# A change to a kernel

A Trainium2 kernel in raw Bass. Each change is traced through the code before it is run; then its result is given, and at the end why.

## The kernel

This version passes the check below.

~~~python
import numpy as np
import concourse.bass as bass
from concourse import mybir
P = 128
class Batch:
    def __init__(self, reg, offset):
        self.reg, self.offset = reg, offset
    def index(self):
        return self.reg + self.offset
    def count(self, per_batch, extra):
        return self.reg * per_batch + (self.offset * per_batch + extra)
def build(nc, xT, x, lang, expert, a_w1, a_b1, a_w2, a_b2, a_gamma, a_beta,
          m_w1, m_b1, m_w2, m_b2, m_we, m_be, out):
    f32, f32r, i32 = mybir.dt.float32, mybir.dt.float32r, mybir.dt.int32
    ALU, ACT = mybir.AluOpType, mybir.ActivationFunctionType
    EPS = 1e-5
    BATCHES, TOK, D = x.shape
    HID = m_b1.shape[0] * m_b1.shape[1]
    SHARED, PART = m_w2.shape[1], m_we.shape[-1]
    LANGS, EXPERTS = a_w1.shape[0], m_we.shape[0]
    KC = D // P
    TT = TOK // P
    HC = HID // P
    LAG = 2
    PAIRS = HC // 2
    def sb(name, shape, dt=f32):
        return nc.alloc_sbuf_tensor(name, shape, dt)
    w1_hi, w1_lo = (sb(f"w1_{h}", [P, HC, KC, P], f32r) for h in ("hi", "lo"))
    w2_hi, w2_lo = (sb(f"w2_{h}", [P, HC, D], f32r) for h in ("hi", "lo"))
    x1T_hi, x1T_lo = (sb(f"x1T_{h}", [P, KC, TOK], f32r) for h in ("hi", "lo"))
    g_raw = sb("g_raw", [P, 2, TOK])
    g_hi, g_lo = (sb(f"g_{h}", [P, 2, TOK], f32r) for h in ("hi", "lo"))
    x1 = sb("x1", [P, TT, D])
    resid = sb("resid", [P, TT, D])
    expert_raw = sb("expert_raw", [P, 2, 2, PART])
    m_bias = sb("m_bias", [P, D])
    m_b1_sb = sb("m_b1_sb", [P, HC])
    xT_raw = sb("xT_raw", [P, 2, TOK])
    xT_hi, xT_lo = (sb(f"xT_{h}", [P, 2, TOK], f32r) for h in ("hi", "lo"))
    x_sb = sb("x_sb", [P, TT, D])
    u = sb("u", [P, 2, D])
    a_w_raw = sb("a_w_raw", [P, 2, D])
    aw1_hi, aw1_lo = (sb(f"aw1_{h}", [P, KC, P], f32r) for h in ("hi", "lo"))
    aw2_hi, aw2_lo = (sb(f"aw2_{h}", [P, D], f32r) for h in ("hi", "lo"))
    h0_raw = xT_raw[:, 0, :]
    h0_hi, h0_lo = (sb(f"h0_{h}", [P, TOK], f32r) for h in ("hi", "lo"))
    b2_bc, gamma_bc, beta_bc = (sb(n, [P, D]) for n in ("b2_bc", "gamma_bc", "beta_bc"))
    a_b1_sb = sb("a_b1_sb", [P, 1])
    stats = sb("stats", [P, 6])
    mean_var = sb("mean_var", [P, 2, 2])
    var_eps = sb("var_eps", [P, 2])
    rstd = sb("rstd", [P, 2])
    spare = sb("spare", [P, 1])
    ones = sb("ones", [P, 1, 1])
    minus_half = sb("minus_half", [P, 1])
    ident = sb("ident", [P, P])
    w_raw = resid
    up = [nc.alloc_psum_tensor(f"up{n}", [P, TOK], f32) for n in range(2)]
    down = [nc.alloc_psum_tensor(f"down{t}", [P, D], f32) for t in range(TT)]
    aux = [nc.alloc_psum_tensor(f"aux{n}", [P, TOK], f32) for n in range(2)]
    def sem(name):
        return nc.alloc_semaphore(name)
    in_xT = [sem(f"in_xT{n}") for n in range(2)]
    in_x = [sem(f"in_x{t}") for t in range(TT)]
    in_aw = [sem(f"in_aw{n}") for n in range(2)]
    in_vec, in_b1, in_mb, in_const = sem("in_vec"), sem("in_b1"), sem("in_mb"), sem("in_const")
    in_e = [sem(f"in_e{n}") for n in range(2)]
    in_w = [sem(f"in_w{n}") for n in range(4)]
    out_done = [sem(f"out_done{t}") for t in range(TT)]
    pe_up, pe_down, pe_y = sem("pe_up"), sem("pe_down"), sem("pe_y")
    pe_a1, pe_a2, pe_tr = sem("pe_a1"), sem("pe_a2"), sem("pe_tr")
    act_g, act_ghi, act_xhi = sem("act_g"), sem("act_ghi"), sem("act_xhi")
    act_h0, act_h0hi, act_x1hi = sem("act_h0"), sem("act_h0hi"), sem("act_x1hi")
    dve_glo, dve_xlo, dve_h0lo, dve_x1lo = sem("dve_glo"), sem("dve_xlo"), sem("dve_h0lo"), sem("dve_x1lo")
    dve_u, dve_st, dve_mv, dve_var, dve_nrm, dve_out = (
        sem(n) for n in ("dve_u", "dve_st", "dve_mv", "dve_var", "dve_nrm", "dve_out"))
    pool_c, pool_ident, pool_aw, pool_awh = sem("pool_c"), sem("pool_ident"), sem("pool_aw"), sem("pool_awh")
    pool_xb, pool_rstd, pool_gm, pool_x1, pool_res = (
        sem(n) for n in ("pool_xb", "pool_rstd", "pool_gm", "pool_x1", "pool_res"))
    pool_eh, pool_e, pool_wh, pool_w = sem("pool_eh"), sem("pool_e"), sem("pool_wh"), sem("pool_w")
    def raw(ap):
        return ap.bitcast(f32)
    def three_passes(eng, bank, a_hi, a_lo, b_hi, b_lo, first, last):
        eng.matmul(bank, a_hi, b_hi, start=first, stop=False)
        eng.matmul(bank, a_hi, b_lo, start=False, stop=False)
        return eng.matmul(bank, a_lo, b_hi, start=False, stop=last)
    def pe_up_step(eng, i, j):
        if j >= 2:
            eng.wait_ge(act_g, i.count(HC, j - 1))
        eng.wait_ge(pool_w, 2 * j + 1)
        for k in range(KC):
            if j == 0:
                eng.wait_ge(dve_x1lo, i.count(KC, k + 1))
            last = three_passes(eng, up[j % 2][:, :], w1_hi[:, j, k, :], w1_lo[:, j, k, :],
                                x1T_hi[:, k, :], x1T_lo[:, k, :], k == 0, k == KC - 1)
        last.then_inc(pe_up, 1)
    def pe_down_step(eng, i, j):
        if j == 0:
            eng.wait_ge(dve_out, i.count(TT, 0))
        eng.wait_ge(pool_w, 2 * j + 2)
        if j % 2 == 0:
            eng.wait_ge(pool_e, i.count(PAIRS, j // 2 + 1))
        eng.wait_ge(dve_glo, i.count(HC, j + 1))
        for t in range(TT):
            s = slice(t * P, (t + 1) * P)
            last = three_passes(eng, down[t][:, :], g_hi[:, j % 2, s], g_lo[:, j % 2, s],
                                w2_hi[:, j, :], w2_lo[:, j, :], j == 0, j == HC - 1)
            if j == HC - 1:
                last.then_inc(pe_y, 1)
            elif t == TT - 1:
                last.then_inc(pe_down, 1)
    def pe_adapter_up(eng, m, k):
        if k == 0:
            eng.wait_ge(pool_aw, m.count(2, 1))
        eng.wait_ge(dve_xlo, m.count(KC, k + 1))
        three_passes(eng, aux[0][:, :], aw1_hi[:, k, :], aw1_lo[:, k, :], xT_hi[:, k % 2, :],
                     xT_lo[:, k % 2, :], k == 0, k == KC - 1).then_inc(pe_a1, 1)
    def pe_adapter_down(eng, m, t):
        if t == 0:
            eng.wait_ge(pool_aw, m.count(2, 2))
            eng.wait_ge(dve_h0lo, m.count(1, 1))
        if t >= 2:
            eng.wait_ge(dve_u, m.count(TT, t - 1))
        s = slice(t * P, (t + 1) * P)
        three_passes(eng, aux[(t + 1) % 2][:, :], h0_hi[:, s], h0_lo[:, s],
                     aw2_hi[:, :], aw2_lo[:, :], True, True).then_inc(pe_a2, 1)
    def pe_transpose(eng, m, c):
        if c == 0:
            eng.wait_ge(pool_x1, m.count(TT, TT))
        if c >= 2:
            eng.wait_ge(dve_x1lo, m.count(KC, c - 1))
        for t in range(TT):
            last = eng.transpose(aux[(c + 1) % 2][:, t * P:(t + 1) * P],
                                 x1[:, t, c * P:(c + 1) * P], ident[:, :])
        last.then_inc(pe_tr, 1)
    def act_gelu(eng, i, j):
        eng.wait_ge(pe_up, i.count(HC, j + 1))
        eng.wait_ge(dve_glo, i.count(HC, max(j - 1, 0)))
        eng.activation(g_raw[:, j % 2, :], up[j % 2][:, :], ACT.Gelu,
                       bias=m_b1_sb[:, j:j + 1]).then_inc(act_g, 1)
    def act_gelu_hi(eng, i, j):
        eng.wait_ge(act_g, i.count(HC, j + 1))
        if j >= 2:
            eng.wait_ge(pe_down, i.count(HC - 1, j - 1))
        else:
            eng.wait_ge(pe_y, i.count(TT, 0))
        eng.copy(g_hi[:, j % 2, :], g_raw[:, j % 2, :]).then_inc(act_ghi, 1)
    def act_xT_hi(eng, m, k):
        eng.wait_ge(in_xT[k % 2], m.count(16 * KC // 2, 16 * (k // 2 + 1)))
        eng.wait_ge(pe_a1, m.count(KC, max(k - 1, 0)))
        eng.copy(xT_hi[:, k % 2, :], xT_raw[:, k % 2, :]).then_inc(act_xhi, 1)
    def act_relu(eng, m):
        eng.wait_ge(pe_a1, m.count(KC, KC))
        eng.wait_ge(dve_xlo, m.count(KC, KC))
        eng.wait_ge(in_b1, m.count(16, 16))
        eng.activation(h0_raw, aux[0][:, :], ACT.Relu, bias=a_b1_sb[:, 0:1]).then_inc(act_h0, 1)
        eng.wait_ge(act_h0, m.count(1, 1))
        eng.wait_ge(pe_a2, m.count(TT, 0))
        eng.copy(h0_hi[:, :], h0_raw).then_inc(act_h0hi, 1)
    def act_x1T_hi(eng, m, c):
        eng.wait_ge(pe_tr, m.count(KC, c + 1))
        eng.wait_ge(pe_up, m.count(HC, 0))
        eng.copy(x1T_hi[:, c, :], aux[(c + 1) % 2][:, :]).then_inc(act_x1hi, 1)
    def dve_gelu_lo(eng, i, j):
        eng.wait_ge(act_ghi, i.count(HC, j + 1))
        eng.tensor_tensor(g_lo[:, j % 2, :], g_raw[:, j % 2, :], raw(g_hi[:, j % 2, :]),
                          ALU.subtract).then_inc(dve_glo, 1)
    def dve_xT_lo(eng, m, k):
        eng.wait_ge(act_xhi, m.count(KC, k + 1))
        eng.tensor_tensor(xT_lo[:, k % 2, :], xT_raw[:, k % 2, :], raw(xT_hi[:, k % 2, :]),
                          ALU.subtract).then_inc(dve_xlo, 1)
    def dve_relu_lo(eng, m):
        eng.wait_ge(act_h0hi, m.count(1, 1))
        eng.tensor_tensor(h0_lo[:, :], h0_raw, raw(h0_hi[:, :]), ALU.subtract).then_inc(dve_h0lo, 1)
    def dve_x1T_lo(eng, m, c):
        eng.wait_ge(act_x1hi, m.count(KC, c + 1))
        eng.tensor_tensor(x1T_lo[:, c, :], aux[(c + 1) % 2][:, :], raw(x1T_hi[:, c, :]),
                          ALU.subtract).then_inc(dve_x1lo, 1)
    def dve_moments(eng, m, t):
        s = t % 2
        eng.wait_ge(pe_a2, m.count(TT, t + 1))
        eng.wait_ge(pool_xb, m.count(2 * TT, 2 * t + 1))
        eng.tensor_tensor(u[:, s, :], aux[(t + 1) % 2][:, :], u[:, s, :], ALU.add).then_inc(dve_u, 1)
        eng.wait_ge(dve_u, m.count(TT, t + 1))
        eng.bn_stats(stats[:, :], u[:, s, :]).then_inc(dve_st, 1)
        eng.wait_ge(dve_st, m.count(TT, t + 1))
        eng.memset(spare[:, :], 0.0)
        eng.bn_aggr(mean_var[:, s, :], stats[:, :]).then_inc(dve_mv, 1)
        eng.wait_ge(dve_mv, m.count(TT, t + 1))
        eng.tensor_scalar(var_eps[:, s:s + 1], mean_var[:, s, 1:2], EPS, None, ALU.add).then_inc(dve_var, 1)
    def dve_normalise(eng, m, t):
        s = t % 2
        eng.wait_ge(pool_rstd, m.count(TT, t + 1))
        eng.tensor_scalar(u[:, s, :], u[:, s, :], mean_var[:, s, 0:1], rstd[:, s:s + 1],
                          ALU.subtract, ALU.mult).then_inc(dve_nrm, 1)
    def dve_output(eng, i, t):
        eng.wait_ge(pe_y, i.count(TT, t + 1))
        eng.wait_ge(pool_res, i.count(TT, t + 1))
        eng.tensor_tensor(resid[:, t, :], down[t][:, :], resid[:, t, :], ALU.add).then_inc(dve_out, 1)
    def pool_adapter_weights(eng, m, n):
        hi, lo = ((aw1_hi[:, :, :].rearrange("p k n -> p (k n)"), aw1_lo[:, :, :].rearrange("p k n -> p (k n)"))
                  if n == 0 else (aw2_hi[:, :], aw2_lo[:, :]))
        eng.wait_ge(in_aw[n], m.count(16, 16))
        eng.wait_ge(pe_a1 if n == 0 else pe_a2, m.count(KC if n == 0 else TT, 0))
        eng.tensor_tensor(hi, a_w_raw[:, n, :], ones[:, 0, :].to_broadcast([P, D]), ALU.mult).then_inc(pool_awh, 1)
        eng.wait_ge(pool_awh, m.count(2, n + 1))
        eng.tensor_tensor(lo, a_w_raw[:, n, :], raw(hi), ALU.subtract).then_inc(pool_aw, 1)
    def pool_bias(eng, m, t):
        s = t % 2
        eng.wait_ge(in_x[t], m.count(16, 16))
        if t == 0:
            eng.wait_ge(in_vec, m.count(48, 48))
        eng.wait_ge(pool_x1, m.count(TT, max(t - 1, 0)))
        eng.tensor_tensor(u[:, s, :], x_sb[:, t, :], b2_bc[:, :], ALU.add).then_inc(pool_xb, 1)
        eng.wait_ge(pool_xb, m.count(2 * TT, 2 * t + 1))
        eng.tensor_tensor(x_sb[:, t, :], x_sb[:, t, :], beta_bc[:, :], ALU.add).then_inc(pool_xb, 1)
    def pool_rsqrt(eng, m, t):
        s = t % 2
        eng.wait_ge(dve_var, m.count(TT, t + 1))
        eng.wait_ge(dve_nrm, m.count(TT, max(t - 1, 0)))
        eng.tensor_tensor(rstd[:, s:s + 1], var_eps[:, s:s + 1], minus_half[:, :], ALU.pow).then_inc(pool_rstd, 1)
    def pool_finish(eng, m, t, has_last):
        s = t % 2
        eng.wait_ge(dve_nrm, m.count(TT, t + 1))
        eng.tensor_tensor(u[:, s, :], u[:, s, :], gamma_bc[:, :], ALU.mult).then_inc(pool_gm, 1)
        eng.wait_ge(pool_gm, m.count(TT, t + 1))
        eng.wait_ge(pool_xb, m.count(2 * TT, 2 * t + 2))
        if has_last:
            eng.wait_ge(pool_res, m.count(TT, 0))
        eng.wait_ge(pe_tr, m.count(KC, 0))
        eng.tensor_tensor(x1[:, t, :], u[:, s, :], x_sb[:, t, :], ALU.add).then_inc(pool_x1, 1)
    def pool_residual(eng, i, t):
        eng.wait_ge(pool_x1, i.count(TT, TT))
        eng.wait_ge(in_mb, i.count(16, 32))
        eng.wait_ge(out_done[t], i.count(16, 0))
        eng.tensor_tensor(resid[:, t, :], x1[:, t, :], m_bias[:, :], ALU.add).then_inc(pool_res, 1)
    def pool_expert(eng, m, p, has_last):
        js, cols = slice(2 * p, 2 * p + 2), slice(SHARED, D)
        eng.wait_ge(in_e[p % 2], m.count(16 * PAIRS // 2, 16 * (p // 2 + 1)))
        if has_last:
            last = Batch(m.reg, m.offset - 1)
            if p < PAIRS - 1:
                eng.wait_ge(pe_down, last.count(HC - 1, 2 * p + 2))
            else:
                eng.wait_ge(pe_y, last.count(TT, TT))
        eng.tensor_tensor(w2_hi[:, js, cols], expert_raw[:, p % 2, :, :], ones[:, :, :].to_broadcast([P, 2, PART]), ALU.mult).then_inc(pool_eh, 1)
        eng.wait_ge(pool_eh, m.count(PAIRS, p + 1))
        eng.tensor_tensor(w2_lo[:, js, cols], expert_raw[:, p % 2, :, :], raw(w2_hi[:, js, cols]),
                          ALU.subtract).then_inc(pool_e, 1)
    def pool_weights(eng, j, n):
        slot = (2 * j + n) % 4
        if n == 0:
            src = w_raw[:, slot, :]
            hi, lo = (w[:, j, :, :].rearrange("p k n -> p (k n)") for w in (w1_hi, w1_lo))
        else:
            src = w_raw[:, slot, 0:SHARED]
            hi, lo = (w[:, j, 0:SHARED] for w in (w2_hi, w2_lo))
        eng.wait_ge(in_w[slot], 16 * ((2 * j + n) // 4 + 1))
        eng.tensor_copy(hi, src).then_inc(pool_wh, 1)
        eng.wait_ge(pool_wh, 2 * j + n + 1)
        eng.tensor_tensor(lo, src, raw(hi), ALU.subtract).then_inc(pool_w, 1)
    def load_xT(eng, m, k):
        if k < 2:
            eng.wait_ge(dve_xlo, m.count(KC, 0))
            if k == 0:
                eng.wait_ge(dve_h0lo, m.count(1, 0))
        else:
            eng.wait_ge(dve_xlo, m.count(KC, k - 1))
        eng.dma_start(xT_raw[:, k % 2, :], xT[m.index(), k, :, :]).then_inc(in_xT[k % 2], 16)
    def load_layer0(eng, m, language):
        eng.wait_ge(pool_aw, m.count(2, 0))
        eng.dma_start(a_w_raw[:, 0, :], a_w1[language, :, :]).then_inc(in_aw[0], 16)
        eng.dma_start(a_w_raw[:, 1, :], a_w2[language, :, :]).then_inc(in_aw[1], 16)
        eng.wait_ge(act_h0, m.count(1, 0))
        eng.dma_start(a_b1_sb[:, :], a_b1[language, :, :]).then_inc(in_b1, 16)
        eng.wait_ge(pool_x1, m.count(TT, 0))
        for dst, src in ((b2_bc, a_b2), (gamma_bc, a_gamma), (beta_bc, a_beta)):
            eng.dma_start(dst[:, :], src[language, :, :].to_broadcast([P, D])).then_inc(in_vec, 16)
        for t in range(TT):
            eng.dma_start(x_sb[:, t, :], x[m.index(), t * P:(t + 1) * P, :]).then_inc(in_x[t], 16)
    def load_expert(eng, m, expert_id, p):
        eng.wait_ge(pool_e, m.count(PAIRS, max(p - 1, 0)))
        eng.dma_start(expert_raw[:, p % 2, :, :], m_we[expert_id, p, :, :, :]).then_inc(in_e[p % 2], 16)
    def load_expert_bias(eng, m, expert_id):
        eng.wait_ge(pool_res, m.count(TT, 0))
        eng.dma_start(m_bias[:, SHARED:D], m_be[expert_id, :, :].to_broadcast([P, PART])).then_inc(in_mb, 16)
    def store(eng, i, t):
        eng.wait_ge(dve_out, i.count(TT, t + 1))
        eng.dma_start(out[i.index(), t * P:(t + 1) * P, :], resid[:, t, :]).then_inc(out_done[t], 16)
    def ids(eng, m):
        language = eng.value_load(lang[0:1, bass.ds(m.index(), 1)], min_val=0, max_val=LANGS - 1)
        expert_id = eng.value_load(expert[0:1, bass.ds(m.index(), 1)], min_val=0, max_val=EXPERTS - 1)
        return language, expert_id
    XT, A1, RELU, A2, LN = 1, 2, 6, 7, 8
    def pe_iteration(eng, i, m):
        for j in range(HC):
            pe_up_step(eng, i, j)
            if m:
                if A1 <= j < A1 + KC:
                    pe_adapter_up(eng, m, j - A1)
                if A2 <= j < A2 + TT:
                    pe_adapter_down(eng, m, j - A2)
                if j >= HC - 2:
                    pe_transpose(eng, m, j - (HC - 2))
            if j >= LAG:
                pe_down_step(eng, i, j - LAG)
        pe_down_step_order = range(HC - LAG, HC)
        for j in pe_down_step_order:
            if m and j == HC - LAG:
                pe_transpose(eng, m, 2)
            if m and j == HC - LAG + 1:
                pe_transpose(eng, m, 3)
            pe_down_step(eng, i, j)
    def act_iteration(eng, i, m):
        for j in range(HC):
            act_gelu(eng, i, j)
            if m and XT <= j < XT + KC:
                act_xT_hi(eng, m, j - XT)
            if m and j == RELU:
                act_relu(eng, m)
            act_gelu_hi(eng, i, j)
        if m:
            for c in range(KC):
                act_x1T_hi(eng, m, c)
    def dve_iteration(eng, i, m):
        for j in range(HC):
            if m:
                if XT <= j < XT + KC:
                    dve_xT_lo(eng, m, j - XT)
                if j == RELU:
                    dve_relu_lo(eng, m)
                if LN < j <= LN + TT:
                    dve_normalise(eng, m, j - LN - 1)
                if LN <= j < LN + TT:
                    dve_moments(eng, m, j - LN)
            dve_gelu_lo(eng, i, j)
        if m:
            for c in range(KC):
                dve_x1T_lo(eng, m, c)
        for t in range(TT):
            dve_output(eng, i, t)
    def pool_iteration(eng, i, m):
        for t in range(TT):
            pool_residual(eng, i, t)
        if not m:
            return
        for j in range(HC):
            if j < 2:
                pool_adapter_weights(eng, m, j)
            if j in (2, 3):
                pool_bias(eng, m, j - 2)
            if LN < j <= LN + TT:
                t = j - LN - 1
                pool_finish(eng, m, t, True)
                if t + 2 < TT:
                    pool_bias(eng, m, t + 2)
            if LN <= j < LN + TT:
                pool_rsqrt(eng, m, j - LN)
            if j >= 4 and j % 2 == 0:
                pool_expert(eng, m, (j - 4) // 2, True)
        for p in range((HC - 4) // 2, PAIRS):
            pool_expert(eng, m, p, True)
    def sp_iteration(eng, i, m):
        if m:
            language, expert_id = ids(eng, m)
            load_xT(eng, m, 0)
            load_xT(eng, m, 1)
            load_layer0(eng, m, language)
            load_expert(eng, m, expert_id, 0)
            load_expert(eng, m, expert_id, 1)
            load_expert_bias(eng, m, expert_id)
            load_xT(eng, m, 2)
            load_xT(eng, m, 3)
            for p in range(2, PAIRS):
                load_expert(eng, m, expert_id, p)
        for t in range(TT):
            store(eng, i, t)
    def run(eng, iteration):
        with eng.Fori(0, BATCHES - 1) as reg:
            iteration(eng, Batch(reg, 0), Batch(reg, 1))
        iteration(eng, Batch(0, BATCHES - 1), None)
    first = Batch(0, 0)
    block_ctx = nc.Block()
    with block_ctx as block:
        @block.sync
        def _(eng):
            language, expert_id = ids(eng, first)
            load_xT(eng, first, 0)
            load_xT(eng, first, 1)
            load_layer0(eng, first, language)
            load_xT(eng, first, 2)
            load_xT(eng, first, 3)
            for j in range(HC):
                for n in range(2):
                    v = 2 * j + n
                    if v >= 4:
                        eng.wait_ge(pool_w, v - 3)
                    if n == 0:
                        eng.dma_start(w_raw[:, v % 4, :], m_w1[j, :, :]).then_inc(in_w[v % 4], 16)
                    else:
                        eng.dma_start(w_raw[:, v % 4, 0:SHARED], m_w2[j * P:(j + 1) * P, :]).then_inc(in_w[v % 4], 16)
                if j % 2 == 0:
                    load_expert(eng, first, expert_id, j // 2)
                if j == 0:
                    eng.dma_start(m_b1_sb[:, :], m_b1).then_inc(in_const, 16)
                    eng.dma_start(m_bias[:, 0:SHARED], m_b2.to_broadcast([P, SHARED])).then_inc(in_mb, 16)
                    load_expert_bias(eng, first, expert_id)
            run(eng, sp_iteration)
            for t in range(TT):
                eng.wait_ge(out_done[t], 16 * BATCHES)
        @block.tensor
        def _(eng):
            for k in range(KC):
                pe_adapter_up(eng, first, k)
            for t in range(TT):
                pe_adapter_down(eng, first, t)
            eng.wait_ge(pool_ident, 1)
            for c in range(KC):
                pe_transpose(eng, first, c)
            run(eng, pe_iteration)
        @block.scalar
        def _(eng):
            for k in range(KC):
                act_xT_hi(eng, first, k)
            act_relu(eng, first)
            for c in range(KC):
                act_x1T_hi(eng, first, c)
            eng.wait_ge(in_const, 16)
            run(eng, act_iteration)
        @block.vector
        def _(eng):
            for k in range(KC):
                dve_xT_lo(eng, first, k)
            dve_relu_lo(eng, first)
            for t in range(TT + 1):
                if t > 0:
                    dve_normalise(eng, first, t - 1)
                if t < TT:
                    dve_moments(eng, first, t)
            for c in range(KC):
                dve_x1T_lo(eng, first, c)
            run(eng, dve_iteration)
        @block.gpsimd
        def _(eng):
            eng.memset(minus_half[:, :], -0.5).then_inc(pool_c, 1)
            eng.memset(ident[:, :], 0.0).then_inc(pool_c, 1)
            eng.memset(ones[:, :, :], 1.0).then_inc(pool_c, 1)
            eng.wait_ge(pool_c, 3)
            eng.affine_select(out=ident[:, :], in_=ident[:, :], compare_op=ALU.not_equal, fill=1.0,
                              base=0, pattern=[[-1, P]], channel_multiplier=1).then_inc(pool_ident, 1)
            pool_adapter_weights(eng, first, 0)
            pool_adapter_weights(eng, first, 1)
            pool_bias(eng, first, 0)
            pool_bias(eng, first, 1)
            for t in range(TT + 1):
                if t > 0:
                    pool_finish(eng, first, t - 1, False)
                    if t + 1 < TT:
                        pool_bias(eng, first, t + 1)
                if t < TT:
                    pool_rsqrt(eng, first, t)
            for j in range(HC):
                pool_weights(eng, j, 0)
                pool_weights(eng, j, 1)
                if j % 2 == 0:
                    pool_expert(eng, first, j // 2, False)
            eng.wait_ge(pool_w, 2 * HC)
            run(eng, pool_iteration)
def kernel(x, itok_B_0_8, itok_B_0_7, L0_cond_W1, L0_cond_b1, L0_cond_W2, L0_cond_b2,
           L0_cond_gamma, L0_cond_beta, L1_cond_W1, L1_cond_b1, L1_cond_W2, L1_cond_b2,
           L1_cond_We, L1_cond_be):
    import concourse.bacc as bacc
    from concourse.bass_utils import run_bass_kernel_spmd
    B, S, D = x.shape
    L, _, A = L0_cond_W1.shape
    HID = L1_cond_W1.shape[1]
    E, _, PART = L1_cond_We.shape
    KC, HC = D // P, HID // P
    c = np.ascontiguousarray
    arrays = {
        "xT": c(np.asarray(x).transpose(0, 2, 1).reshape(B, KC, P, S)),
        "x": c(x),
        "lang": c(np.asarray(itok_B_0_8).reshape(1, B)),
        "expert": c(np.asarray(itok_B_0_7).reshape(1, B)),
        "a_w1": c(np.asarray(L0_cond_W1).reshape(L, KC, P, A).transpose(0, 2, 1, 3).reshape(L, P, KC * A)),
        "a_b1": c(np.asarray(L0_cond_b1).reshape(L, A, 1)),
        "a_w2": c(L0_cond_W2),
        "a_b2": c(np.asarray(L0_cond_b2).reshape(L, 1, D)),
        "a_gamma": c(np.asarray(L0_cond_gamma).reshape(L, 1, D)),
        "a_beta": c(np.asarray(L0_cond_beta).reshape(L, 1, D)),
        "m_w1": c(np.asarray(L1_cond_W1).reshape(KC, P, HC, P).transpose(2, 1, 0, 3).reshape(HC, P, KC * P)),
        "m_b1": c(np.asarray(L1_cond_b1).reshape(HC, P).T),
        "m_w2": c(L1_cond_W2),
        "m_b2": c(np.asarray(L1_cond_b2).reshape(1, D - PART)),
        "m_we": c(np.asarray(L1_cond_We).reshape(E, HC // 2, 2, P, PART).transpose(0, 1, 3, 2, 4)),
        "m_be": c(np.asarray(L1_cond_be).reshape(E, 1, PART)),
    }
    nc = bacc.Bacc("TRN2", target_bir_lowering=False, num_devices=1, dynamic_dma_scratch_size=256)
    args = [nc.dram_tensor(n, a.shape, mybir.dt.from_np(a.dtype), kind="ExternalInput").ap()
            for n, a in arrays.items()]
    out = nc.dram_tensor("out", (B, S, D), mybir.dt.float32, kind="ExternalOutput").ap()
    build(nc, *args, out)
    return run_bass_kernel_spmd(nc, [arrays], core_ids=[0]).results[0]["out"]
~~~

## The check

Each version is built for the chip and then run in the instruction-level simulator with its race detector on. The run must end, and the outputs must be finite and agree with the reference within bounds. A version can fail by a data race, a semaphore race, a deadlock, NaN or inf, wrong values, a read of memory that it has not written, or a refusal by the build. The simulator fills memory that was never written with NaN and refuses most reads of bytes that still belong to an earlier tile. The race detector takes semaphore waits and drains, with what follows from them, as order. Queue order serves between TensorE's matmuls and transposes, except in the row-tile case below; on another engine it does not order a compute instruction's write after an earlier compute instruction's read, whatever the distance. It also counts as data races, when nothing orders them, two engines on one PSUM bank and 32-partition quadrant, reads included; two matmuls from different row tiles of one tiling mode into one bank and quadrant; and two Pool instructions in which different Q7 cores both read or both write the same 16 partitions, the cores being counted from each operand's start partition. A wait on an engine's compute instruction covers its earlier compute instructions. Most reads of SBUF or PSUM bytes last written under another tensor's name are refused, padding included.

## Change 1, to the kernel above

~~~diff
--- before.py
+++ after.py
@@ -77,7 +77,8 @@
     pool_c, pool_ident, pool_aw, pool_awh = sem("pool_c"), sem("pool_ident"), sem("pool_aw"), sem("pool_awh")
     pool_xb, pool_rstd, pool_gm, pool_x1, pool_res = (
         sem(n) for n in ("pool_xb", "pool_rstd", "pool_gm", "pool_x1", "pool_res"))
-    pool_eh, pool_e, pool_wh, pool_w = sem("pool_eh"), sem("pool_e"), sem("pool_wh"), sem("pool_w")
+    pool_eh, pool_e = sem("pool_eh"), sem("pool_e")
+    act_whi, dve_w = sem("act_whi"), sem("dve_w")
     def raw(ap):
         return ap.bitcast(f32)
     def three_passes(eng, bank, a_hi, a_lo, b_hi, b_lo, first, last):
@@ -87,7 +88,7 @@
     def pe_up_step(eng, i, j):
         if j >= 2:
             eng.wait_ge(act_g, i.count(HC, j - 1))
-        eng.wait_ge(pool_w, 2 * j + 1)
+        eng.wait_ge(dve_w, 2 * j + 1)
         for k in range(KC):
             if j == 0:
                 eng.wait_ge(dve_x1lo, i.count(KC, k + 1))
@@ -97,7 +98,7 @@
     def pe_down_step(eng, i, j):
         if j == 0:
             eng.wait_ge(dve_out, i.count(TT, 0))
-        eng.wait_ge(pool_w, 2 * j + 2)
+        eng.wait_ge(dve_w, 2 * j + 2)
         if j % 2 == 0:
             eng.wait_ge(pool_e, i.count(PAIRS, j // 2 + 1))
         eng.wait_ge(dve_glo, i.count(HC, j + 1))
@@ -145,6 +146,17 @@
         else:
             eng.wait_ge(pe_y, i.count(TT, 0))
         eng.copy(g_hi[:, j % 2, :], g_raw[:, j % 2, :]).then_inc(act_ghi, 1)
+    def weight_tiles(j, n):
+        slot = (2 * j + n) % 4
+        if n == 0:
+            return (w_raw[:, slot, :],
+                    *(w[:, j, :, :].rearrange("p k n -> p (k n)") for w in (w1_hi, w1_lo)))
+        return (w_raw[:, slot, 0:SHARED], w2_hi[:, j, 0:SHARED], w2_lo[:, j, 0:SHARED])
+    def act_weights_hi(eng, j):
+        for n in range(2):
+            src, hi, _ = weight_tiles(j, n)
+            eng.wait_ge(in_w[(2 * j + n) % 4], 16 * ((2 * j + n) // 4 + 1))
+            eng.copy(hi, src).then_inc(act_whi, 1)
     def act_xT_hi(eng, m, k):
         eng.wait_ge(in_xT[k % 2], m.count(16 * KC // 2, 16 * (k // 2 + 1)))
         eng.wait_ge(pe_a1, m.count(KC, max(k - 1, 0)))
@@ -165,6 +177,11 @@
         eng.wait_ge(act_ghi, i.count(HC, j + 1))
         eng.tensor_tensor(g_lo[:, j % 2, :], g_raw[:, j % 2, :], raw(g_hi[:, j % 2, :]),
                           ALU.subtract).then_inc(dve_glo, 1)
+    def dve_weights_lo(eng, j):
+        for n in range(2):
+            src, hi, lo = weight_tiles(j, n)
+            eng.wait_ge(act_whi, 2 * j + n + 1)
+            eng.tensor_tensor(lo, src, raw(hi), ALU.subtract).then_inc(dve_w, 1)
     def dve_xT_lo(eng, m, k):
         eng.wait_ge(act_xhi, m.count(KC, k + 1))
         eng.tensor_tensor(xT_lo[:, k % 2, :], xT_raw[:, k % 2, :], raw(xT_hi[:, k % 2, :]),
@@ -247,18 +264,6 @@
         eng.wait_ge(pool_eh, m.count(PAIRS, p + 1))
         eng.tensor_tensor(w2_lo[:, js, cols], expert_raw[:, p % 2, :, :], raw(w2_hi[:, js, cols]),
                           ALU.subtract).then_inc(pool_e, 1)
-    def pool_weights(eng, j, n):
-        slot = (2 * j + n) % 4
-        if n == 0:
-            src = w_raw[:, slot, :]
-            hi, lo = (w[:, j, :, :].rearrange("p k n -> p (k n)") for w in (w1_hi, w1_lo))
-        else:
-            src = w_raw[:, slot, 0:SHARED]
-            hi, lo = (w[:, j, 0:SHARED] for w in (w2_hi, w2_lo))
-        eng.wait_ge(in_w[slot], 16 * ((2 * j + n) // 4 + 1))
-        eng.tensor_copy(hi, src).then_inc(pool_wh, 1)
-        eng.wait_ge(pool_wh, 2 * j + n + 1)
-        eng.tensor_tensor(lo, src, raw(hi), ALU.subtract).then_inc(pool_w, 1)
     def load_xT(eng, m, k):
         if k < 2:
             eng.wait_ge(dve_xlo, m.count(KC, 0))
@@ -278,6 +283,14 @@
             eng.dma_start(dst[:, :], src[language, :, :].to_broadcast([P, D])).then_inc(in_vec, 16)
         for t in range(TT):
             eng.dma_start(x_sb[:, t, :], x[m.index(), t * P:(t + 1) * P, :]).then_inc(in_x[t], 16)
+    def load_weights(eng, chunks):
+        for j in chunks:
+            for n in range(2):
+                v = 2 * j + n
+                if v >= 4:
+                    eng.wait_ge(dve_w, v - 3)
+                src = m_w1[j, :, :] if n == 0 else m_w2[j * P:(j + 1) * P, :]
+                eng.dma_start(w_raw[:, v % 4, 0:src.shape[-1]], src).then_inc(in_w[v % 4], 16)
     def load_expert(eng, m, expert_id, p):
         eng.wait_ge(pool_e, m.count(PAIRS, max(p - 1, 0)))
         eng.dma_start(expert_raw[:, p % 2, :, :], m_we[expert_id, p, :, :, :]).then_inc(in_e[p % 2], 16)
@@ -291,6 +304,10 @@
         language = eng.value_load(lang[0:1, bass.ds(m.index(), 1)], min_val=0, max_val=LANGS - 1)
         expert_id = eng.value_load(expert[0:1, bass.ds(m.index(), 1)], min_val=0, max_val=EXPERTS - 1)
         return language, expert_id
+    first = Batch(0, 0)
+    EARLY = 6
+    def weights_at(j):
+        return [w for w in (EARLY + 2 * j, EARLY + 2 * j + 1) if w < HC]
     XT, A1, RELU, A2, LN = 1, 2, 6, 7, 8
     def pe_iteration(eng, i, m):
         for j in range(HC):
@@ -314,6 +331,9 @@
     def act_iteration(eng, i, m):
         for j in range(HC):
             act_gelu(eng, i, j)
+            if i is first:
+                for w in weights_at(j):
+                    act_weights_hi(eng, w)
             if m and XT <= j < XT + KC:
                 act_xT_hi(eng, m, j - XT)
             if m and j == RELU:
@@ -324,6 +344,9 @@
                 act_x1T_hi(eng, m, c)
     def dve_iteration(eng, i, m):
         for j in range(HC):
+            if i is first:
+                for w in weights_at(j):
+                    dve_weights_lo(eng, w)
             if m:
                 if XT <= j < XT + KC:
                     dve_xT_lo(eng, m, j - XT)
@@ -340,8 +363,9 @@
         for t in range(TT):
             dve_output(eng, i, t)
     def pool_iteration(eng, i, m):
-        for t in range(TT):
-            pool_residual(eng, i, t)
+        if i is not first:
+            for t in range(TT):
+                pool_residual(eng, i, t)
         if not m:
             return
         for j in range(HC):
@@ -349,6 +373,10 @@
                 pool_adapter_weights(eng, m, j)
             if j in (2, 3):
                 pool_bias(eng, m, j - 2)
+            if i is first and j == LN:
+                eng.wait_ge(dve_w, 2 * HC)
+                for t in range(TT):
+                    pool_residual(eng, i, t)
             if LN < j <= LN + TT:
                 t = j - LN - 1
                 pool_finish(eng, m, t, True)
@@ -366,20 +394,26 @@
             load_xT(eng, m, 0)
             load_xT(eng, m, 1)
             load_layer0(eng, m, language)
+            if i is first:
+                load_weights(eng, weights_at(0) + weights_at(1) + weights_at(2))
+            load_xT(eng, m, 2)
+            if i is first:
+                load_weights(eng, weights_at(3))
+            load_xT(eng, m, 3)
+            if i is first:
+                load_weights(eng, weights_at(4) + weights_at(5) + weights_at(6))
             load_expert(eng, m, expert_id, 0)
             load_expert(eng, m, expert_id, 1)
             load_expert_bias(eng, m, expert_id)
-            load_xT(eng, m, 2)
-            load_xT(eng, m, 3)
             for p in range(2, PAIRS):
                 load_expert(eng, m, expert_id, p)
         for t in range(TT):
             store(eng, i, t)
     def run(eng, iteration):
-        with eng.Fori(0, BATCHES - 1) as reg:
+        iteration(eng, first, Batch(0, 1))
+        with eng.Fori(1, BATCHES - 1) as reg:
             iteration(eng, Batch(reg, 0), Batch(reg, 1))
         iteration(eng, Batch(0, BATCHES - 1), None)
-    first = Batch(0, 0)
     block_ctx = nc.Block()
     with block_ctx as block:
         @block.sync
@@ -390,21 +424,12 @@
             load_layer0(eng, first, language)
             load_xT(eng, first, 2)
             load_xT(eng, first, 3)
-            for j in range(HC):
-                for n in range(2):
-                    v = 2 * j + n
-                    if v >= 4:
-                        eng.wait_ge(pool_w, v - 3)
-                    if n == 0:
-                        eng.dma_start(w_raw[:, v % 4, :], m_w1[j, :, :]).then_inc(in_w[v % 4], 16)
-                    else:
-                        eng.dma_start(w_raw[:, v % 4, 0:SHARED], m_w2[j * P:(j + 1) * P, :]).then_inc(in_w[v % 4], 16)
-                if j % 2 == 0:
-                    load_expert(eng, first, expert_id, j // 2)
-                if j == 0:
-                    eng.dma_start(m_b1_sb[:, :], m_b1).then_inc(in_const, 16)
-                    eng.dma_start(m_bias[:, 0:SHARED], m_b2.to_broadcast([P, SHARED])).then_inc(in_mb, 16)
-                    load_expert_bias(eng, first, expert_id)
+            load_weights(eng, range(EARLY))
+            eng.dma_start(m_b1_sb[:, :], m_b1).then_inc(in_const, 16)
+            eng.dma_start(m_bias[:, 0:SHARED], m_b2.to_broadcast([P, SHARED])).then_inc(in_mb, 16)
+            load_expert_bias(eng, first, expert_id)
+            for p in range(PAIRS):
+                load_expert(eng, first, expert_id, p)
             run(eng, sp_iteration)
             for t in range(TT):
                 eng.wait_ge(out_done[t], 16 * BATCHES)
@@ -423,6 +448,8 @@
             for k in range(KC):
                 act_xT_hi(eng, first, k)
             act_relu(eng, first)
+            for j in range(EARLY):
+                act_weights_hi(eng, j)
             for c in range(KC):
                 act_x1T_hi(eng, first, c)
             eng.wait_ge(in_const, 16)
@@ -437,6 +464,9 @@
                     dve_normalise(eng, first, t - 1)
                 if t < TT:
                     dve_moments(eng, first, t)
+                dve_weights_lo(eng, t)
+            for j in range(TT + 1, EARLY):
+                dve_weights_lo(eng, j)
             for c in range(KC):
                 dve_x1T_lo(eng, first, c)
             run(eng, dve_iteration)
@@ -459,12 +489,8 @@
                         pool_bias(eng, first, t + 1)
                 if t < TT:
                     pool_rsqrt(eng, first, t)
-            for j in range(HC):
-                pool_weights(eng, j, 0)
-                pool_weights(eng, j, 1)
-                if j % 2 == 0:
-                    pool_expert(eng, first, j // 2, False)
-            eng.wait_ge(pool_w, 2 * HC)
+            for p in range(PAIRS):
+                pool_expert(eng, first, p, False)
             run(eng, pool_iteration)
 def kernel(x, itok_B_0_8, itok_B_0_7, L0_cond_W1, L0_cond_b1, L0_cond_W2, L0_cond_b2,
            L0_cond_gamma, L0_cond_beta, L1_cond_W1, L1_cond_b1, L1_cond_W2, L1_cond_b2,
~~~

### Trace

1. Hunks in order.
   - `pool_wh` and `pool_w` go; `act_whi` and `dve_w` arrive.
   - `pe_up_step` and `pe_down_step` wait on `dve_w` at the old values.
   - `weight_tiles` and `act_weights_hi` are added: ACT copies `w_raw` slots to `w1_hi`/`w2_hi`.
   - `dve_weights_lo` is added: DVE subtracts into `w1_lo`/`w2_lo`.
   - `pool_weights` goes.
   - `load_weights` holds the SP loads into `w_raw`, gated on `dve_w`.
   - `EARLY = 6` and `weights_at` are added, and `first` moves up from below `run`.
   - The ACT and DVE iterations take weights when `i is first`.
   - `pool_iteration` moves `pool_residual` of batch 0 to `j == LN`, behind `dve_w`.
   - `sp_iteration` interleaves weights with xT 2 and 3, and moves the expert loads after xT 3 in every batch.
   - `run` peels batch 0; `Fori` starts at 1.
   - The prologues of SP, ACT, DVE and Pool are rearranged.

2. Sizes. `pe_transpose` is called with `c` of 0 to 3, so KC is 4 and D is 512. `TOK` fills a PSUM bank at 512 fp32 columns, the most a bank holds, so TT is at most 4, and `w_raw = resid` needs four slots, so TT is 4. `LN < j <= LN + TT` must fit, so HC is at least 13, and it is even by `PAIRS`. The four resident weight tensors take 8 KiB per chunk per partition, which rules out 32. HC = 16 is used below; SP's `weights_at(0)` to `weights_at(6)` cover chunks 6 to 19, so no chunk is missed.

3. Are the weight sequences in step? ACT does chunks 0..5 in the prologue, then 6+2j and 7+2j at step j. DVE does `dve_weights_lo(eng, t)` for t = 0..4, then `range(TT + 1, EARLY)` = 5, then the same pairs. SP loads v = 0..11, then 12..31. The ACT wait for v is 16*(v//4+1) on `in_w[v%4]`, one DMA per slot use. DVE waits `act_whi` at v+1 and brings `dve_w` to v+1. All three run in ascending v, so each count names one tile.

4. Can a slot be reloaded while read? v = 4 waits `dve_w` 1, which is the completion of tile 0's subtract; DVE had waited `act_whi` 1, so ACT's read of slot 0 is done too. v = 23 waits 20, tile 19, the same slot 3. v = 31 waits 28, tile 27. The next DMA on an `in_w` semaphore therefore starts only after ACT's wait on the former one passed, so no increment can stand in for another. Width: `src.shape[-1]` is D for `m_w1` and SHARED for `m_w2`, matching what `weight_tiles` reads, so no unwritten column is read.

5. Does PE see both halves? Chunk j waits 2j+1 for w1 and 2j+2 for w2. Those are DVE completions of lo, and DVE followed ACT's hi through `act_whi`. The hi bytes are covered transitively.

6. Prologue deadlock? SP has issued all adapter inputs before `load_weights(eng, range(EARLY))`. v = 11 needs `dve_w` 8, chunk 3, done by DVE at t = 3. Getting there needs `pool_rstd` and `pe_a2`, which rest on Pool and PE work with no weight wait. ACT blocks on chunk 5 (v = 10, 11) before `act_x1T_hi`; nothing DVE does for t ≤ 3 needs ACT beyond `act_relu` and hi copies up to `act_whi` 8, whose loads need at most `dve_w` 4. No cycle. The expert loads follow: p waits `pool_e` p-1, and Pool's loop over `PAIRS` has no PE wait, so they drain.

7. Batch 0, SP against DVE. Before chunk 6, `load_layer0` waits `pool_x1` 4, `pool_aw` 2 and `act_h0` 1, all from the prologue. Chunks 8, 9 (v to 19) need `dve_w` 16: chunk 7, DVE j = 0. Chunks 10, 11 need 20: chunk 9, DVE j = 1. Then xT 2 waits `dve_xlo` 5, given by `dve_xT_lo(0)` at DVE j = 1, after chunks 8 and 9, already loaded. Chunks 12, 13 need 24: chunk 11, DVE j = 2. DVE j = 3 wants chunks 12, 13 and xT 2; both precede. xT 3 waits 6, from j = 2. Chunks 14, 15 need 28: chunk 13, j = 3; DVE j = 4 then takes them and xT 3. ACT uses the same order within a step, weights before xT. No cycle.

8. Is PE starved? `pe_up_step(6)` needs `dve_w` 13, chunk 6, made at DVE j = 0; step 15 needs 31, made at j = 4. ACT at step j first waits `pe_up` j+1, well behind. Adapter-up at j = 2 waits `pool_aw` 3, which Pool gives at j = 0 after `in_aw`, loaded before the weights.

9. The moved experts and bias. Pool in batch 0 does expert 0 at j = 4, expert 1 at j = 6, then residuals at j = 8, then `pool_rsqrt(0)` and expert 2. SP does experts 0, 1, then `load_expert_bias` waiting `pool_res` 4, then expert 2. The residuals need `in_mb` 32 (two prologue DMAs) and `dve_w` 32 (DVE j = 4), neither from that point of SP. So the bias load passes, then expert 2. In later batches residuals run first, xT 2 and 3 wait only on DVE j = 1 and 2, and Pool's first expert comes after its adapter weights, so moving the expert loads closes no loop.

10. Is `resid` overwritten while it serves as `w_raw`? `eng.wait_ge(dve_w, 2 * HC)` precedes `pool_residual`; it covers DVE reads, through `act_whi` ACT reads, and through `in_w` the DMA writes. And x1? `pool_finish` for batch 1 first runs at j = 9, waiting `pool_res` m.count(TT,0) = 4, so residuals read the old x1 first. The m_bias reload also waits `pool_res` 4. `dve_output` waits `pool_res` 1..4. Nothing is left open here.

11. Operands. `eng.copy` from fp32 SBUF to f32r is the form of `act_xT_hi`; the DVE subtract has two SBUF inputs, both from partition 0, so the Trainium skill's rule on inputs starting in different quadrants is met. Pool writes columns SHARED:D of `w2_hi` while ACT may write 0:SHARED: disjoint bytes, interleaved by row. DVE and Pool do likewise in `w2_lo`.

12. Peeling. `Batch(0, 0)` and `Batch(0, 1)` give plain integers; `Batch(reg, 0)` is never `first`. Loop values 1..BATCHES-2 and the final batch complete the set. The number of batches is not printed; with more than two the loop runs. `first` and `EARLY` are bound before any call. No removed semaphore name remains in use.

13. Weighing. No fault was found. The riskiest new access is batch 0's late `pool_residual` write over `w_raw`, closed by `eng.wait_ge(dve_w, 2 * HC)`; next is SP's interleaving with xT 2 and 3, closed by the counts in step 7. Remaining doubt lies in register use by the extra `value_load`s and the interleaved columns. The forecast is a pass.

Verdict before the run: it passes the check (chance of passing: 86 in 100).

### Result

The version passed the check.

## Why change 1 passed

A near version deadlocked:

~~~text
DeadlockException: Deadlock detected!
simulate(): machine quiescent with 25 timeline(s) still parked — deadlock:
  core 0 I-169: parked on SemWait { wait: SyncWait { sync_type: semaphore, id: 156, ant_name: Some("dve_w"), wait_mode: sem_ge_imm, wait_value: Some(13), wait_reg: None }, receive_overhead_ns: 0 }
  core 0 I-2246: parked on SemWait { wait: SyncWait { sync_type: semaphore, id: 100, ant_name: Some("in_xT0"), wait_mode: sem_ge_imm, wait_value: Some(48), wait_reg: None }, receive_overhead_ns: 4 }
[cut]
~~~

From that version to this one (the hunks that bear on the fault; one other is left out):

~~~diff
--- before.py
+++ after.py
@@ -284,4 +284,12 @@
         for t in range(TT):
             eng.dma_start(x_sb[:, t, :], x[m.index(), t * P:(t + 1) * P, :]).then_inc(in_x[t], 16)
+    def load_weights(eng, chunks):
+        for j in chunks:
+            for n in range(2):
+                v = 2 * j + n
+                if v >= 4:
+                    eng.wait_ge(dve_w, v - 3)
+                src = m_w1[j, :, :] if n == 0 else m_w2[j * P:(j + 1) * P, :]
+                eng.dma_start(w_raw[:, v % 4, 0:src.shape[-1]], src).then_inc(in_w[v % 4], 16)
     def load_expert(eng, m, expert_id, p):
         eng.wait_ge(pool_e, m.count(PAIRS, max(p - 1, 0)))
@@ -298,5 +306,5 @@
         return language, expert_id
     first = Batch(0, 0)
-    EARLY = 2
+    EARLY = 6
     def weights_at(j):
         return [w for w in (EARLY + 2 * j, EARLY + 2 * j + 1) if w < HC]
@@ -387,9 +395,15 @@
             load_xT(eng, m, 1)
             load_layer0(eng, m, language)
+            if i is first:
+                load_weights(eng, weights_at(0) + weights_at(1) + weights_at(2))
+            load_xT(eng, m, 2)
+            if i is first:
+                load_weights(eng, weights_at(3))
+            load_xT(eng, m, 3)
+            if i is first:
+                load_weights(eng, weights_at(4) + weights_at(5) + weights_at(6))
             load_expert(eng, m, expert_id, 0)
             load_expert(eng, m, expert_id, 1)
             load_expert_bias(eng, m, expert_id)
-            load_xT(eng, m, 2)
-            load_xT(eng, m, 3)
             for p in range(2, PAIRS):
                 load_expert(eng, m, expert_id, p)
@@ -411,19 +425,10 @@
             load_xT(eng, first, 2)
             load_xT(eng, first, 3)
-            for j in range(HC):
-                for n in range(2):
-                    v = 2 * j + n
-                    if v >= 4:
-                        eng.wait_ge(dve_w, v - 3)
-                    if n == 0:
-                        eng.dma_start(w_raw[:, v % 4, :], m_w1[j, :, :]).then_inc(in_w[v % 4], 16)
-                    else:
-                        eng.dma_start(w_raw[:, v % 4, 0:SHARED], m_w2[j * P:(j + 1) * P, :]).then_inc(in_w[v % 4], 16)
-                if j % 2 == 0:
-                    load_expert(eng, first, expert_id, j // 2)
-                if j == 0:
-                    eng.dma_start(m_b1_sb[:, :], m_b1).then_inc(in_const, 16)
-                    eng.dma_start(m_bias[:, 0:SHARED], m_b2.to_broadcast([P, SHARED])).then_inc(in_mb, 16)
-                    load_expert_bias(eng, first, expert_id)
+            load_weights(eng, range(EARLY))
+            eng.dma_start(m_b1_sb[:, :], m_b1).then_inc(in_const, 16)
+            eng.dma_start(m_bias[:, 0:SHARED], m_b2.to_broadcast([P, SHARED])).then_inc(in_mb, 16)
+            load_expert_bias(eng, first, expert_id)
+            for p in range(PAIRS):
+                load_expert(eng, first, expert_id, p)
             run(eng, sp_iteration)
             for t in range(TT):
~~~

The place most exposed is SP's order in batch 0, because SP feeds both the weights and the next batch's `xT`. Weight chunks are split on ACT and DVE between `act_xT_hi` and `dve_xT_lo`, and each reload waits `eng.wait_ge(dve_w, v - 3)`.

The near version issued every chunk in SP's prologue, while DVE split only chunks 0 and 1 there. DVE took 2, 3 at j = 0 and 4, 5 at j = 1, so `dve_w` stopped at 12. DVE then needed `act_xhi`, and ACT waited `in_xT0` at 16·4/2 + 16 = 48, the second printed wait. That load lay in `sp_iteration`, behind the prologue: v = 16 needs `dve_w` 13. That is the value of the first printed wait. The message does not name engines. PE's `pe_up_step` for chunk 6 also waits 2·6 + 1 = 13, but PE stops earlier, at step 2, where `pe_adapter_up` waits `pool_aw` 3, which needs SP's `load_layer0` for the next batch.

Here the prologue's weight loads stop at `load_weights(eng, range(EARLY))`. Its last tile, v = 11, needs `dve_w` 8, which DVE supplies at t = 3. `load_xT` 0 and 1 then precede chunks 6 to 11, `load_xT` 2 precedes `weights_at(3)`, and `load_xT` 3 precedes `weights_at(4)`.

The deciding rule is from the code: SP passes its waits in order, so a load must precede any SP wait that its consumers can satisfy only after they have taken that load.

On a chip. No chip run of this version is shown, and a pass in the simulator leaves that open.

The trace in hindsight. The forecast was right. Step 7 decided it: chunks 8 and 9 need `dve_w` 16 from j = 0, chunks 10 and 11 need 20 from j = 1, `xT` 2 needs `dve_xlo` 5, and chunks 14 and 15 need 28 from j = 3. Step 6 closed the prologue with `dve_w` 8 at t = 3. 

HC = 16 and the batch count rest on values not printed; `in_xT0` 48 agrees with KC = 4. The pass settles step 13's doubts about register use by the extra `value_load`s and, in the simulator only, about the interleaved columns. It ranked the late `pool_residual` first, whereas the near run failed at the SP order it ranked second.

To carry over. When loads for a new stream move onto a queue that also loads the next batch, walk that queue against its consumers' order: each load must come before any wait on that queue whose semaphore needs the consumer of that load to have advanced past it.
